# A change to a kernel

A Trainium2 kernel in raw Bass. Each change is traced through the code before it is run; then its result is given, and at the end why.

## The inputs

From the reference program:

~~~python
kernel_name = 'mk_xattn_seq_d2_seqx_r8_3f2e01'
~~~

The reference program's inputs, by name, type and shape:

~~~text
x: float32 [4, 256, 128]
ctx_768: float32 [4, 256, 96]
L0_xattn_Wq1: float32 [128, 1024]
L0_xattn_Wk1: float32 [128, 1024]
L0_xattn_Wv1: float32 [128, 1024]
L0_xattn_Wo1: float32 [1024, 128]
L0_xattn_bo1: float32 [128]
L0_xattn_Wq2: float32 [128, 1024]
L0_xattn_Wk2: float32 [96, 1024]
L0_xattn_Wv2: float32 [96, 1024]
L0_xattn_Wo2: float32 [1024, 128]
L0_xattn_bo2: float32 [128]
L0_xattn_Wp: float32 [128, 1024]
L0_xattn_bp: float32 [1024]
L0_xattn_W2: float32 [512, 128]
L0_xattn_b2: float32 [128]
L0_xattn_g1: float32 [128]
L0_xattn_be1: float32 [128]
L0_xattn_g2: float32 [128]
L0_xattn_be2: float32 [128]
L0_xattn_g3: float32 [128]
L0_xattn_be3: float32 [128]
L1_xattn_ln1_g: float32 [128]
L1_xattn_ln1_b: float32 [128]
L1_xattn_ln2_g: float32 [128]
L1_xattn_ln2_b: float32 [128]
L1_xattn_ln3_g: float32 [128]
L1_xattn_ln3_b: float32 [128]
L1_xattn_q1_w: float32 [128, 128]
L1_xattn_k1_w: float32 [128, 128]
L1_xattn_v1_w: float32 [128, 128]
L1_xattn_o1_w: float32 [128, 128]
L1_xattn_o1_b: float32 [128]
L1_xattn_q2_w: float32 [128, 128]
L1_xattn_k2_w: float32 [128, 96]
L1_xattn_v2_w: float32 [128, 96]
L1_xattn_o2_w: float32 [128, 128]
L1_xattn_o2_b: float32 [128]
L1_xattn_ff1_w: float32 [1024, 128]
L1_xattn_ff1_b: float32 [1024]
L1_xattn_ff2_w: float32 [128, 512]
L1_xattn_ff2_b: float32 [128]
~~~

## The kernel

This version passes the check below. Parts that the changes do not touch are left out, as marked.

~~~python
from contextlib import ExitStack
import numpy as np
import concourse.bass as bass
from concourse import mybir
F32 = mybir.dt.float32
F32R = mybir.dt.float32r
ALU = mybir.AluOpType
ACT = mybir.ActivationFunctionType
AX = mybir.AxisListType
NB, T, D, C, H = 4, 256, 128, 96, 16
DH0, DH1 = 64, 8
NCH = 4
EPS = 1e-5
LEVELS = 255.0
ROUND = 12582912.0
NS, NG, NP, RING = 3, 3, 6, 12
UNITS = 4 * NB
PAIRS = H // 2
L1W = ["q1", "k1", "v1", "o1", "q2", "o2", "k2", "v2"]
FULL = 6
SPLIT = {"q1": 0, "k1": 1, "q2": 2, "k2": 3}
def make_plan():
    plan = []
    def merge(main, side):
        n = max(len(main), 1)
        items = [(8.0 * i / n, 0, i, s) for i, s in enumerate(main)]
        items += [(pos, 1, i, s) for i, (pos, s) in enumerate(side)]
        plan.extend(s for *_, s in sorted(items, key=lambda x: x[:3]))
    def attention_inputs(u, side):
        if u >= UNITS:
            return
        if u < 8:
            for m in range(4):
                side += [(0.45 + 2 * m, ("k", u, m)), (0.95 + 2 * m, ("q", u, m))]
            side += [(2 * (i // 4) + (2.1, 2.7, 3.2, 3.5)[i % 4], ("smax", u, i)) for i in range(12)]
            side.append((5.95, ("mT", u, 0)))
            side += [(4.3, ("v", u, 0)), (6.3, ("v", u, 1))]
        elif u == 8:
            side += [(4.8 + 0.22 * i, ("smax", u, i)) for i in range(8)]
            side.append((6.7, ("mT", u, 0)))
            side.append((2.0, ("v", u, 0)))
        else:
            first, step = (1.8, 0.3) if u < 12 else (0.2, 0.43)
            side += [(first + step * i, ("smax", u, i)) for i in range(16)]
            side.append((first + step * 8.4, ("mT", u, 0)))
            side.append((first + step * 16.4, ("mT", u, 1)))
            side.append((1.0, ("v", u, 0)))
    def rest_of_inputs(u, side):
        if u <= 8:
            if u < 8:
                side += [((0.1, 0.7, 1.2, 1.5)[i % 4], ("smax", u, i)) for i in range(12, 16)]
            else:
                side += [(0.1 + 0.25 * (i - 8), ("smax", u, i)) for i in range(8, 16)]
            side.append((1.8 if u < 8 else 2.2, ("mT", u, 1)))
        if u < 8:
            side += [(0.4, ("v", u, 2)), (2.5, ("v", u, 3))]
    plan += [("ln", 0, 0), ("wsplit", 0, 0), ("xh", 0, 0), ("wsplit", 0, 1), ("hT", 0, 0),
             ("kpad", 0, 0), ("q", 0, 0), ("k", 0, 0), ("q", 0, 1), ("k", 0, 1), ("wsplit", 0, 2)]
    plan += [("smax", 0, i) for i in range(8)]
    plan += [("v", 0, 0), ("mT", 0, 0), ("v", 0, 1), ("q", 0, 2), ("k", 0, 2), ("smax", 0, 8), ("st", 0, 0), ("q", 0, 3), ("k", 0, 3),
             ("smax", 0, 9), ("st", 0, 1), ("smax", 0, 10), ("smax", 0, 11)]
    for u in range(UNITS + 2):
        main, side = [], []
        if u < UNITS:
            for p in range(PAIRS):
                for jc in range(2):
                    if p + 1 < PAIRS:
                        main.append(("st", u, 2 * p + 2 + jc))
                    elif u + 1 < UNITS:
                        main.append(("st", u + 1, jc))
                if u < 8:
                    main.append(("pv", u, p))
                    if p % 2:
                        main.append(("L", u, p))
                elif p % 2:
                    main.append(("pv", u, p))
        if u < 3:
            side += [(0.0, ("ln", 0, u + 1)), (0.05, ("xh", 0, u + 1)), (0.1, ("hT", 0, u + 1))]
        rest_of_inputs(u, side)
        if u == 0:
            side += [(0.9, ("csplit", 0, 0)), (1.0, ("load", 1, 0))]
        if u == 1:
            side += [(1.2 + 2.0 * k, ("wsplit", 1, k)) for k in range(3)]
        if u == 2:
            side.append((1.0, ("load", 2, 0)))
        if u == 3:
            side += [(2.7, ("wsplit", 2, 0)), (2.8, ("load", 3, 0)), (5.0, ("qstat", 0, 0)), (6.5, ("qscal", 0, 0))]
        if u in (4, 5):
            side += [((0.2, 2.4, 5.7, 7.0)[k], ("qw", 0, 4 * (u - 4) + k)) for k in range(4)]
        if u == 5:
            side.append((7.8, ("qsplit", 0, 0)))
        if u == 7:
# ... lines 93 to 97 left out
        if u == 13:
            side.append((2.0, ("qsplit", 1, 0)))
        if 6 <= u <= 13:
            side.append((5.4 if u < 10 else 1.3, ("qk", u + 2, 0)))
        if u == 7:
            side += [(3.2, ("stack", 8, 0)), (7.1, ("stack", 8, 1)), (7.2, ("stack", 9, 2))]
        if 9 <= u <= 10:
            side.append((0.05, ("stack", u + 1, 2)))
        if 10 <= u <= 13:
            side.append((4.1, ("stack", u + 2, 0)))
        if 11 <= u <= 14:
            side.append((0.05, ("stack", u + 1, 1)))
        attention_inputs(u + 1, side)
        c = u - 1
        if 0 <= c < 8:
            side += [(0.3, ("rcp", c, 0)), (1.2, ("rread", c, 0)), (4.1, ("wo", c, 0))]
            k = 1 + c // 4
            side += [(4.5, ("ln", k, c % 4)), (4.9, ("xh", k, c % 4)), (5.3, ("hT", k, c % 4))]
        elif 8 <= c < UNITS:
            side += [(0.8, ("uT", c, 0)), (1.2, ("uT", c, 1)), (1.8, ("oT", c, 0)), (2.4, ("wo", c, 0))]
            k = 2 + c // 4
            side += [(2.7, ("ln", k, c % 4)), (3.5, ("xh", k, c % 4)), (4.3, ("hT", k, c % 4))]
        for layer, first in ((0, 6), (1, 14)):
            b = u - first
            if 0 <= b < NB:
                f = 4 * layer + b
                side += [(0.4 + 0.01 * c4, ("ff1", f, c4)) for c4 in range(NCH)] + [(1.6, ("ff2", f, 0))]
                if layer == 0:
                    at = 1.9 if u < 9 else 3.7
                    side += [(at, ("ln", 3, b)), (at + 0.7, ("xh", 3, b)), (at + 1.4, ("hT", 3, b))]
                else:
                    side.append((3.1, ("out", b, 0)))
        merge(main, side)
    return plan
GENERAL = {"q", "k", "smax", "mT", "v", "wo", "hT", "ff1", "ff2", "qk", "uT", "oT"}
def build(nc, x_in, ctx_in, w3_in, wo_in, wp_in, w2_in, l1_in, ff1_in, ff2_in, cols_in, rows_in, out):
    plan = make_plan()
    order, uses, n_of = {}, {}, {}
    in_bank, turn, last_denominators = [0] * (NG + 1), 0, 1
    for s in plan:
        order[s] = n_of.get(s[0], 0)
# ... lines 139 to 148 left out
    with ctx:
        def sb(name, shape, dt=F32, scope=ctx):
            return scope.enter_context(nc.sbuf_tensor(name, shape, dt))
        def sem(name):
            return ctx.enter_context(nc.semaphore(name))
# ... lines 154 to 160 left out
        QS, KS = [Q1, Q2], [K1, K2]
        V = sb("v", [D, 2, H * DH0])
        Pr = [sb(f"p{i}", [D, 2 * T]) for i in range(NP)]
        U = sb("u", [D, RING, T])
        R = sb("r", [D, PAIRS, T])
        Rc = sb("r_rows", [D, T])
        Wo = [sb(f"wo{a}", [D, PAIRS, D]) for a in range(2)]
        stage = sb("stage", [D, 3, 1024])
# ... lines 169 to 172 left out
        cols = sb("cols", [D, 12 + 16])
# ... lines 174 to 177 left out
        lsel = sb("l_select", [D, 4, 32])
# ... lines 179 to 185 left out
        W3 = [[sb("wqkv0_hi", [D, 3, 1024], F32R, early), sb("wqkv0_lo", [D, 3, 1024], F32R, early)]]
        early.close()
        Wf = [[sb("wp_hi", [D, 1024], F32R), sb("wp_lo", [D, 1024], F32R)]]
# ... lines 189 to 193 left out
        QKh = gT[:, 0:2, :].rearrange("p a b -> p (a b)").bitcast(F32R)
        QKl = gT[:, 2:4, :].rearrange("p a b -> p (a b)").bitcast(F32R)
# ... lines 196 to 202 left out
        on = sb("o_norm", [D, 2, D])
        oT = sb("o_t", [D, T])
        r_dram = [nc.dram_tensor(f"r_scratch{i}", [H, T], F32).ap() for i in range(2)]
        qk_dram = [nc.dram_tensor(f"qk_scratch{i}", [2, D, 2 * T], F32).ap() for i in range(2)]
        pad_dram = nc.dram_tensor("pad_scratch", [2, 1, H, T], F32).ap()
        ps = [ctx.enter_context(nc.psum_tensor(f"bank{i}", [D, 512], F32)) for i in range(8)]
        SB, UB, LB, GB = ps[0:NS], ps[NS], ps[NS + 1], ps[NS + 2:8] + [ps[NS + 1]]
        g_ready = [sem(f"g_ready{i}") for i in range(NG + 1)]
        g_free = [sem(f"g_free{i}") for i in range(NG + 1)]
        hi_done = sem("hi_done")
        st_done = sem("st_done")
        exp_done = sem("exp_done")
        p_used = sem("p_used")
        u_ready, u_free = sem("u_ready"), sem("u_free")
        r_done = sem("r_done")
        r_put = sem("r_put")
# ... lines 219 to 226 left out
        consts = sem("consts")
        q_padded, k_padded = sem("q_padded"), sem("k_padded")
        loaded = [sem(f"loaded{i}") for i in range(5)]
        x_in_sem = sem("x_in")
        misc_in = sem("misc_in")
        wo_loaded = sem("wo_loaded")
        c_in = sem("c_in")
        c_split = sem("c_split")
        w_hi, w_lo = sem("w_hi"), sem("w_lo")
        qk_put = sem("qk_put")
        stacked = [[sem(f"stacked{i}{j}") for j in range(2)] for i in range(2)]
        zeroed = sem("zeroed")
# ... lines 239 to 246 left out
        def filled(eng, s):
            k, n = uses[s]
            eng.wait_ge(g_ready[k], n + 1)
        def emptied(eng, s):
            k, n = uses[s]
            eng.wait_ge(g_free[k], n + 1)
        def st_four(eng, u, m):
            eng.wait_ge(st_done, 16 * u + 4 * (m + 1))
        def st_half(eng, u, half):
            eng.wait_ge(st_done, 16 * u + 8 * (half + 1))
        def st_through(eng, u):
            eng.wait_ge(st_done, 16 * (u + 1))
# ... lines 259 to 264 left out
        def u_index(u, p):
            return 8 * u + p if u < 8 else 64 + 4 * (u - 8) + p // 2
        def u_end(u):
            return 8 * (u + 1) if u < 8 else 64 + 4 * (u - 7)
        def unit_of(idx):
            return idx // 8 if idx < 64 else 8 + (idx - 64) // 4
        def released(eng, n):
            if n < 128:
                eng.wait_ge(p_used, n // 4 + 1)
            else:
                eng.wait_ge(u_ready, 64 + (n - 128) // 4 + 1)
        def wait_stacked(eng, u, half):
            k = half if ("stack", u, 0) in order else 1
            done = sum(1 for s in plan if s[0] == "stack" and s[1] <= u and (s[1] - u) % 2 == 0 and (s[2] > 0) == k)
            eng.wait_ge(stacked[u % 2][k], 128 * done)
        def kdim(a):
            return D if a % 2 == 0 else C
        def heads(m, odd):
            return slice(4 * m + odd, 4 * m + odd + 3, 2)
        ROWS = [slice(0, 64), slice(64, 128)]
        def view3(ap, n):
            return ap.rearrange("p (a b) -> p a b", a=n)
        block = ctx.enter_context(nc.Block())
        @block.sync
        def _(sp):
            def load_attn(a):
                for k in range(3):
                    r = D if k == 0 else kdim(a)
                    sp.dma_start(stage[0:r, k, :], w3_in[a][k]).then_inc(loaded[a], 16)
            sp.dma_start(x[:, 0:2, :], x_in[:, 0:2, :]).then_inc(x_in_sem, 16)
            load_attn(0)
            sp.dma_start(cols[:, :], cols_in).then_inc(misc_in, 16)
            sp.dma_start(rows[:, :, :], rows_in.partition_broadcast(D)).then_inc(misc_in, 16)
            sp.dma_start(x[:, 2:8, :], x_in[:, 2:8, :]).then_inc(misc_in, 16)
            sp.dma_start(R[0:C, 0:4, :].rearrange("p a b -> p (a b)"), ctx_in).then_inc(c_in, 16)
            for a in range(2):
                sp.dma_start(Wo[a][:, :, :], wo_in[a]).then_inc(wo_loaded, 16)
            for s in plan:
                name, u, i = s
                if name == "load":
                    if u == 1:
                        sp.wait_ge(w_lo, 3)
                        load_attn(1)
                    elif u == 2:
                        sp.wait_ge(w_lo, 6)
                        sp.dma_start(stage[:, 0, :], wp_in).then_inc(loaded[2], 16)
                        sp.dma_start(W2[0][:, :, :], w2_in).then_inc(loaded[2], 16)
                    elif u == 3:
                        filled(sp, ("k", 3, 3))
                        filled(sp, ("v", 3, 3))
                        sp.dma_start(L1[:, 0:FULL, :], l1_in[0]).then_inc(loaded[3], 16)
                        sp.dma_start(L1[0:C, FULL:8, :], l1_in[1]).then_inc(loaded[3], 16)
                    elif u == 4:
                        filled(sp, ("k", 7, 3))
                        filled(sp, ("v", 7, 3))
                        sp.wait_ge(w_lo, 7)
                        sp.dma_start(F1, ff1_in).then_inc(loaded[4], 16)
                        sp.dma_start(W2[1][:, :, :], ff2_in).then_inc(loaded[4], 16)
                        sp.dma_start(cf[:, :], ctx_in).then_inc(loaded[4], 16)
                elif name == "kpad":
                    sp.wait_ge(k_padded, 1)
# ... lines 326 to 373 left out
                elif name == "qk":
                    emptied(sp, s)
                    if order[s] >= 2:
                        for half in range(2):
                            wait_stacked(sp, u - 2, half)
                    sp.dma_start(qk_dram[u % 2][0], QKh[:, :].bitcast(F32)).then_inc(qk_put, 16)
                    sp.dma_start(qk_dram[u % 2][1], QKl[:, :].bitcast(F32)).then_inc(qk_put, 16)
                elif name == "stack":
                    sp.wait_ge(qk_put, 32 * (order[("qk", u, 0)] + 1))
                    if i == 0:
                        st_half(sp, max(u - 2, 7), 0)
                    else:
                        st_through(sp, max(u - 2, 7))
                    hs = (slice(0, 8), slice(8, 16), slice(0, 16))[i]
                    if u in (8, 9):
                        sp.wait_ge(pad_put, 64)
                        sp.dma_start(KS[u % 2][32:C, hs, :].bitcast(F32),
                                     pad_dram[0][:, hs, :].partition_broadcast(C - 32)).then_inc(padded[i], 16)
                        sp.dma_start(KS[u % 2][C:C + 1, hs, :].bitcast(F32), pad_dram[1][:, hs, :]).then_inc(padded[i], 16)
                    sc = qk_dram[u % 2].rearrange("s (h d) i -> s d h i", d=DH1)
                    for t in range(4):
                        sp.dma_start(QS[u % 2][8 * t:8 * t + 8, hs, :].bitcast(F32), sc[t // 2][:, hs, 0:T])\
                          .then_inc(stacked[u % 2][i > 0], 16)
                        sp.dma_start(KS[u % 2][8 * t:8 * t + 8, hs, :].bitcast(F32), sc[t % 2][:, hs, T:2 * T])\
                          .then_inc(stacked[u % 2][i > 0], 16)
                elif name == "out":
                    emptied(sp, ("ff2", 4 + u, 0))
                    sp.dma_start(out[:, 2 * u:2 * u + 2, :], x[:, 2 * u:2 * u + 2, :]).then_inc(out_done, 16)
            sp.wait_ge(out_done, 16 * NB)
        @block.gpsimd
        def _(g):
            chain, zeroes, quantized = [0], [0], [0]
            def link(ins):
                ins.then_inc(pool, 1)
                chain[0] += 1
                g.wait_ge(pool, chain[0])
# ... lines 410 to 419 left out
            def quantize(w, j):
                r, n = w.shape
                sc = lambda k: qs[0:r, k, j:j + 1]
                t = stage[0:r, 1, 0:n]
                link(g.tensor_scalar(t, w, sc(8), ROUND, ALU.mult, ALU.add))
                link(g.tensor_scalar(t, t, -ROUND, sc(3), ALU.add, ALU.max))
                link(g.tensor_scalar(t, t, sc(4), sc(2), ALU.min, ALU.mult))
                link(g.tensor_tensor(t, t, w, ALU.subtract))
                g.tensor_tensor(w, w, t, ALU.add).then_inc(q_quant, 1)
                g.wait_ge(q_quant, quantized[0] + 1)
                quantized[0] += 1
            for s in plan:
                name, u, i = s
                if name == "rread":
                    g.wait_ge(r_got, 32 * (u + 1))
                    g.wait_ge(u_free, u_end(u))
                    for half in range(2):
# ... lines 437 to 446 left out
                elif name == "xh":
                    g.wait_ge(ln_applied, order[s] + 1)
                    if order[s] == 0:
                        g.wait_ge(misc_in, 48)
                    for t in range(2):
                        ins = g.tensor_tensor(x[:, 2 * i + t, :], x[:, 2 * i + t, :], rows[:, u, :], ALU.add)
                        if t == 0:
# ... lines 454 to 456 left out
                elif name == "kpad":
                    for odd in range(2):
                        rest, hs = ROWS[1 - odd], slice(odd, H, 2)
                        link(g.memset(K2[rest, hs, :].bitcast(F32), 0.0))
                        g.memset(K2[rest.start:rest.start + 1, hs, :].bitcast(F32), 1.0).then_inc(k_padded, 1)
                        g.wait_ge(k_padded, odd + 1)
                elif name == "qstat":
# ... lines 464 to 473 left out
                        quantize(W2[1][:, i - 8, :], 1)
                elif name == "v" and u in (8, 9):
                    if u == 8:
                        g.wait_ge(w_lo, 2)
                    else:
                        g.wait_ge(u_ready, u_end(7))
                    w = V1[u % 2]
                    link(g.memset(w[:, :, :, DH1:32], 0.0))
                    g.memset(w[:, :, :, DH1:DH1 + 1], 1.0).then_inc(zeroed, 1)
                    zeroes[0] += 1
                    g.wait_ge(zeroed, zeroes[0])
        @block.scalar
        def _(act):
            for s in plan:
                name, u, i = s
                if name in GENERAL:
                    bank = GB[uses[s][0]]
                    free = g_free[uses[s][0]]
                if name == "wsplit":
                    act.wait_ge(loaded[u], 48 if u < 2 else 32)
                    if u < 2:
                        rk = D if i == 0 else kdim(u)
                        dst, src = W3[u][0][0:rk, i, :], stage[0:rk, i, :]
                    else:
                        filled(act, ("k", 3, 3))
                        filled(act, ("v", 3, 3))
                        dst, src = Wf[0][0][:, :], stage[:, 0, :]
                    act.activation(dst, src, ACT.Copy).then_inc(w_hi, 1)
                elif name in ("q", "k"):
                    filled(act, s)
# ... lines 504 to 528 left out
                elif name == "st":
# ... lines 530 to 533 left out
                    act.activation(Pr[n % NP][:, :], SB[n % NS][:, :], ACT.Exp,
                                   scale=float(DH0 if u < 8 else DH1) ** -0.5).then_inc(exp_done, 1)
                elif name == "pv":
                    n = u_index(u, i)
                    act.wait_ge(u_ready, n + 1)
                    if n >= RING:
                        w = unit_of(n - RING)
                        filled(act, ("wo", w, 0) if w < 8 else ("uT", w, 1))
                    act.activation(U[:, n % RING, :], UB[:, 0:T], ACT.Copy).then_inc(u_free, 1)
                elif name == "hT":
                    filled(act, s)
                    if order[s] == 0:
                        act.wait_ge(misc_in, 48)
                    act.activation(hh[:, i, :], bank[:, 0:T], ACT.Identity, bias=cols[:, 2 * u + 1:2 * u + 2],
                                   scale=cols[:, 2 * u:2 * u + 1]).then_inc(hi_done, 1)
                elif name == "ff1":
                    filled(act, s)
# ... lines 551 to 556 left out
                elif name == "qk":
                    filled(act, s)
                    if order[s] >= 1:
                        act.wait_ge(qk_put, 32 * order[s])
                    if order[s] < NB:
                        filled(act, ("ff2", order[s], 0))
                    act.activation(QKh[:, :], bank[:, :], ACT.Copy).then_inc(hi_done, 1)
                elif name == "oT":
                    filled(act, s)
# ... lines 566 to 569 left out
        def _(v):
            chain = [0]
            def link(ins):
                ins.then_inc(dve, 1)
                chain[0] += 1
                v.wait_ge(dve, chain[0])
# ... lines 576 to 578 left out
            for s in plan:
# ... lines 580 to 583 left out
                if name == "csplit":
                    v.wait_ge(c_in, 16)
                    raw = R[0:C, 0:4, :].rearrange("p a b -> p (a b)")
                    v.tensor_copy(chi[:, :], raw).then_inc(c_split, 1)
                    v.wait_ge(c_split, 1)
                    v.tensor_tensor(clo[:, :], raw, chi[:, :].bitcast(F32), ALU.subtract).then_inc(c_split, 1)
                elif name == "wsplit":
                    v.wait_ge(w_hi, order[s] + 1)
                    if u < 2:
                        rk = D if i == 0 else kdim(u)
                        dst, src = [W3[u][k][0:rk, i, :] for k in range(2)], stage[0:rk, i, :]
                    else:
                        dst, src = [Wf[0][k][:, :] for k in range(2)], stage[:, 0, :]
                    v.tensor_tensor(dst[1], src, dst[0].bitcast(F32), ALU.subtract).then_inc(w_lo, 1)
                elif name in ("q", "k"):
                    if u >= 1:
                        st_four(v, u - 1, i)
# ... lines 601 to 627 left out
                elif name == "wo":
                    filled(v, s)
                    b = u % 4
                    v.wait_ge(xb_done, order[("xh", [0, 1, 3, 4][u // 4], b)] + 1)
                    v.tensor_tensor(x[:, 2 * b:2 * b + 2, :], view3(bank[:, 0:T], 2), x[:, 2 * b:2 * b + 2, :],
                                    ALU.add).then_inc(free, 1)
                elif name == "ff2":
                    filled(v, s)
                    b = u % 4
                    v.wait_ge(xb_done, order[("xh", 2 + 3 * (u // 4), b)] + 1)
                    v.tensor_tensor(x[:, 2 * b:2 * b + 2, :], view3(bank[:, 0:T], 2), x[:, 2 * b:2 * b + 2, :],
                                    ALU.add).then_inc(free, 1)
                elif name == "ln":
                    if u == 0:
                        v.wait_ge(x_in_sem, 16) if i == 0 else v.wait_ge(misc_in, 48)
                    elif u == 3:
                        emptied(v, ("ff2", i, 0))
                    else:
# ... lines 646 to 665 left out
                elif name == "hT":
# ... lines 667 to 671 left out
                    v.tensor_scalar(dst, bank[:, 0:T], cols[:, 2 * u:2 * u + 1], cols[:, 2 * u + 1:2 * u + 2],
                                    ALU.mult, ALU.add).then_inc(free, 1)
                    emptied(v, s)
                    v.tensor_tensor(hl[:, i, :], dst, hh[:, i, :].bitcast(F32), ALU.subtract).then_inc(h_split, 1)
                elif name == "ff1":
                    v.wait_ge(hi_done, hi_count[s])
                    layer = u // 4
                    if u >= 1:
                        filled(v, ("ff2", u - 1, 0))
                        v.wait_ge(qk_put, 32 * (u if u < NB else 2 * NB))
                    v.scalar_tensor_tensor(gT[:, i, :], bank[:, T:2 * T], cols[:, 12 + 8 * layer + i:13 + 8 * layer + i],
                                           gl[:, i % 2, :], ALU.add, ALU.mult).then_inc(free, 1)
                elif name == "qk":
                    v.wait_ge(hi_done, hi_count[s])
                    if order[s] >= 1:
                        v.wait_ge(qk_put, 32 * order[s])
                    if order[s] < NB:
                        filled(v, ("ff2", order[s], 0))
                    v.tensor_tensor(QKl[:, :], bank[:, :], QKh[:, :].bitcast(F32), ALU.subtract).then_inc(free, 1)
                elif name == "uT":
                    filled(v, s)
# ... lines 693 to 735 left out
        def _(pe):
            def claim(s):
                k, n = uses[s]
                if n:
                    pe.wait_ge(g_free[k], n)
                elif k == NG:
                    pe.wait_ge(r_done, 8)
                return GB[k]
            def three(dst, w, m, k, start=True, stop=True):
                pe.matmul(dst, w[0], m[0], start=start, stop=False, skip_group_check=True)
                pe.matmul(dst, w[1], m[0], start=False, stop=False, skip_group_check=True)
                return pe.matmul(dst, w[0], m[1], start=False, stop=stop, skip_group_check=True)
            pe.wait_ge(consts, 1)
            for s in plan:
# ... lines 750 to 753 left out
                if name in ("q", "k"):
                    a, b = u // 4, u % 4
                    j = 0 if name == "q" else 1
                    of_ctx = a == 1 and name == "k"
                    pe.wait_ge(w_lo, order[("wsplit", a, j)] + 1)
                    if of_ctx:
                        pe.wait_ge(c_split, 2)
                        src = [chi[:, b * T:b * T + T], clo[:, b * T:b * T + T]]
                    else:
                        pe.wait_ge(h_split, order[("hT", a, b)] + 1)
                        src = [hh[:, b, :], hl[:, b, :]]
                    rk = C if of_ctx else D
# ... lines 766 to 791 left out
                elif name == "v":
                    b = u % 4
                    if u < 8:
                        a, dk, half, jc = u // 4, kdim(u // 4), i // 2, i % 2
                        pe.wait_ge(w_lo, order[("wsplit", a, 2)] + 1)
                        at = b * T + jc * D
                        if a == 0:
                            pe.wait_ge(h_split, order[("hT", 0, b)] + 1)
                            keys = [w[:, b, jc * D:jc * D + D] for w in (hh, hl)]
                        else:
# ... lines 802 to 840 left out
                elif name == "pv":
# ... lines 842 to 855 left out
                    else:
                        emptied(pe, ("v", u, 0))
                        pe.wait_ge(zeroed, 1 if u == 8 else 2)
                        for jc in range(2):
                            for c in range(4):
                                h = 4 * (i // 2) + c
                                pr = Pr[order[("st", u, 2 * (h // 2) + jc)] % NP]
                                ins = pe.matmul(bank[32 * c:32 * c + 32, 0:T], V1[u % 2][:, jc, h, :],
                                                pr[:, (h % 2) * T:(h % 2) * T + T], start=(jc == 0), stop=(jc == 1),
                                                tile_position=(0, 32 * c))
                    ins.then_inc(u_ready, 1)
                elif name == "L":
                    k = i // 2
                    if k == 0 and u >= 1:
                        pe.wait_ge(r_done, u)
                    for jc in range(2):
                        for c in range(4):
                            h = 4 * k + c
                            pr = Pr[order[("st", u, 2 * (h // 2) + jc)] % NP]
                            ins = pe.matmul(LB[32 * c:32 * c + 32, 0:T], lsel[:, k, :], pr[:, (h % 2) * T:(h % 2) * T + T],
                                            start=(k == 0 and jc == 0), stop=(k == 3 and jc == 1),
                                            tile_position=(0, 32 * c))
                    ins.then_inc(p_used, 1)
                elif name == "wo":
                    if u < 8:
# ... lines 881 to 898 left out
                elif name == "ff1":
                    layer, b = u // 4, u % 4
                    pe.wait_ge(h_split, order[("hT", 2 + 3 * layer, b)] + 1)
                    if layer == 0:
                        pe.wait_ge(w_lo, 7)
                    else:
                        pe.wait_ge(q_split, 2)
                    for half, ch in ((0, NCH + i), (1, i)):
# ... lines 907 to 909 left out
                elif name == "ff2":
                    layer = u // 4
                    emptied(pe, ("ff1", u, NCH - 1))
                    if layer == 0:
                        pe.wait_ge(loaded[2], 32)
                    else:
                        pe.wait_ge(q_quant, 20)
# ... lines 917 to 943 left out
def kernel(**inputs):
# ... lines 945 to 967 left out
    t = {n: nc.dram_tensor("in_" + n, w.shape, F32, kind="ExternalInput").ap() for n, w in arrays.items()}
    out = nc.dram_tensor("out", (D, 2 * NB, D), F32, kind="ExternalOutput").ap()
# ... lines 970 to 976 left out
~~~

## The check

Each version is built for the chip and then run in the instruction-level simulator with its race detector on. The run must end, and the outputs must be finite and agree with the reference within bounds. A version can fail by a data race, a semaphore race, a deadlock, NaN or inf, wrong values, a read of memory that it has not written, or a refusal by the build. The simulator fills memory that was never written with NaN and refuses most reads of bytes that still belong to an earlier tile. The race detector takes semaphore waits and drains, with what follows from them, as order. Queue order serves between TensorE's matmuls and transposes, except in the row-tile case below; on another engine it does not order a compute instruction's write after an earlier compute instruction's read, whatever the distance. It also counts as data races, when nothing orders them, two engines on one PSUM bank and 32-partition quadrant, reads included; two matmuls from different row tiles of one tiling mode into one bank and quadrant; and two Pool instructions in which different Q7 cores both read or both write the same 16 partitions, the cores being counted from each operand's start partition. A wait on an engine's compute instruction covers its earlier compute instructions. Most reads of SBUF or PSUM bytes last written under another tensor's name are refused, padding included.

## Change 1, to the kernel above

~~~diff
--- before.py
+++ after.py
@@ -36,30 +36,30 @@
             side.append((5.95, ("mT", u, 0)))
             side += [(4.3, ("v", u, 0)), (6.3, ("v", u, 1))]
         elif u == 8:
-            side += [(4.8 + 0.22 * i, ("smax", u, i)) for i in range(8)]
-            side.append((6.7, ("mT", u, 0)))
+            side += [(4.4 + 0.2 * i, ("smax", u, i)) for i in range(8)]
+            side.append((6.1, ("mT", u, 0)))
             side.append((2.0, ("v", u, 0)))
         else:
-            first, step = (1.8, 0.3) if u < 12 else (0.2, 0.43)
+            first, step = {9: (2.4, 0.25), 10: (1.0, 0.38)}.get(u, (0.2, 0.43))
             side += [(first + step * i, ("smax", u, i)) for i in range(16)]
-            side.append((first + step * 8.4, ("mT", u, 0)))
-            side.append((first + step * 16.4, ("mT", u, 1)))
+            side.append((max(4.6, first + step * 9), ("mT", u, 0)))
+            side.append((7.9, ("mT", u, 1)))
             side.append((1.0, ("v", u, 0)))
     def rest_of_inputs(u, side):
         if u <= 8:
             if u < 8:
                 side += [((0.1, 0.7, 1.2, 1.5)[i % 4], ("smax", u, i)) for i in range(12, 16)]
             else:
-                side += [(0.1 + 0.25 * (i - 8), ("smax", u, i)) for i in range(8, 16)]
-            side.append((1.8 if u < 8 else 2.2, ("mT", u, 1)))
+                side += [(1.0 + 0.15 * (i - 8), ("smax", u, i)) for i in range(8, 16)]
+            side.append((1.8 if u < 8 else 2.3, ("mT", u, 1)))
         if u < 8:
             side += [(0.4, ("v", u, 2)), (2.5, ("v", u, 3))]
-    plan += [("ln", 0, 0), ("wsplit", 0, 0), ("xh", 0, 0), ("wsplit", 0, 1), ("hT", 0, 0),
-             ("kpad", 0, 0), ("q", 0, 0), ("k", 0, 0), ("q", 0, 1), ("k", 0, 1), ("wsplit", 0, 2)]
-    plan += [("smax", 0, i) for i in range(8)]
-    plan += [("v", 0, 0), ("mT", 0, 0), ("v", 0, 1), ("q", 0, 2), ("k", 0, 2), ("smax", 0, 8), ("st", 0, 0), ("q", 0, 3), ("k", 0, 3),
-             ("smax", 0, 9), ("st", 0, 1), ("smax", 0, 10), ("smax", 0, 11)]
-    for u in range(UNITS + 2):
+    plan += [("ln", 0, 0), ("wsplit", 0, 1), ("xh", 0, 0), ("wsplit", 0, 0), ("hT", 0, 0), ("kpad", 0, 0)]
+    plan += [("k", 0, 0), ("q", 0, 0), ("k", 0, 1), ("q", 0, 1), ("wsplit", 0, 2), ("ln", 0, 1), ("k", 0, 2), ("q", 0, 2)]
+    plan += [("smax", 0, i) for i in range(4)] + [("xh", 0, 1), ("v", 0, 0)]
+    plan += [("smax", 0, i) for i in range(4, 8)] + [("mT", 0, 0), ("hT", 0, 1), ("k", 0, 3), ("q", 0, 3), ("v", 0, 1)]
+    plan += [("smax", 0, 8), ("smax", 0, 9), ("st", 0, 0), ("smax", 0, 10), ("st", 0, 1), ("smax", 0, 11)]
+    for u in range(UNITS + 1):
         main, side = [], []
         if u < UNITS:
             for p in range(PAIRS):
@@ -68,25 +68,29 @@
                         main.append(("st", u, 2 * p + 2 + jc))
                     elif u + 1 < UNITS:
                         main.append(("st", u + 1, jc))
+                if p == 0 and 1 <= u <= 8:
+                    main.append(("L", u - 1, PAIRS - 1))
+                elif p % 2 == 0 and 1 <= p and u < 8:
+                    main.append(("L", u, p - 1))
                 if u < 8:
                     main.append(("pv", u, p))
-                    if p % 2:
-                        main.append(("L", u, p))
                 elif p % 2:
                     main.append(("pv", u, p))
-        if u < 3:
-            side += [(0.0, ("ln", 0, u + 1)), (0.05, ("xh", 0, u + 1)), (0.1, ("hT", 0, u + 1))]
+        if u < 2:
+            side += [(2.7, ("ln", 0, u + 2)), (3.6, ("xh", 0, u + 2)), (4.7, ("hT", 0, u + 2))]
         rest_of_inputs(u, side)
         if u == 0:
-            side += [(0.9, ("csplit", 0, 0)), (1.0, ("load", 1, 0))]
+            side += [(0.9, ("csplit", 0, 0)), (2.0, ("load", 1, 0))]
         if u == 1:
             side += [(1.2 + 2.0 * k, ("wsplit", 1, k)) for k in range(3)]
         if u == 2:
-            side.append((1.0, ("load", 2, 0)))
+            side.append((2.0, ("load", 2, 0)))
         if u == 3:
-            side += [(2.7, ("wsplit", 2, 0)), (2.8, ("load", 3, 0)), (5.0, ("qstat", 0, 0)), (6.5, ("qscal", 0, 0))]
+            side += [(2.7, ("wsplit", 2, 0)), (2.8, ("load", 3, 0)), (6.3, ("qstat", 0, 0))]
+        if u == 4:
+            side.append((0.1, ("qscal", 0, 0)))
         if u in (4, 5):
-            side += [((0.2, 2.4, 5.7, 7.0)[k], ("qw", 0, 4 * (u - 4) + k)) for k in range(4)]
+            side += [((0.4, 2.4, 5.7, 7.0)[k], ("qw", 0, 4 * (u - 4) + k)) for k in range(4)]
         if u == 5:
             side.append((7.8, ("qsplit", 0, 0)))
         if u == 7:
@@ -98,35 +102,34 @@
         if u == 13:
             side.append((2.0, ("qsplit", 1, 0)))
         if 6 <= u <= 13:
-            side.append((5.4 if u < 10 else 1.3, ("qk", u + 2, 0)))
+            side.append((5.4 if u < 8 else 4.2 if u < 10 else 1.3, ("qk", u + 2, 0)))
         if u == 7:
-            side += [(3.2, ("stack", 8, 0)), (7.1, ("stack", 8, 1)), (7.2, ("stack", 9, 2))]
-        if 9 <= u <= 10:
-            side.append((0.05, ("stack", u + 1, 2)))
-        if 10 <= u <= 13:
-            side.append((4.1, ("stack", u + 2, 0)))
-        if 11 <= u <= 14:
+            side += [(3.2, ("stack", 8, 0)), (6.6, ("stack", 8, 1)), (6.7, ("stack", 9, 2))]
+        if 8 <= u <= 13:
+            side.append((5.0 if u < 10 else 4.1, ("stack", u + 2, 0)))
+        if 9 <= u <= 14:
             side.append((0.05, ("stack", u + 1, 1)))
         attention_inputs(u + 1, side)
         c = u - 1
         if 0 <= c < 8:
-            side += [(0.3, ("rcp", c, 0)), (1.2, ("rread", c, 0)), (4.1, ("wo", c, 0))]
+            side += [(0.7, ("rcp", c, 0)), (1.6, ("rread", c, 0)), (4.5, ("wo", c, 0))]
             k = 1 + c // 4
-            side += [(4.5, ("ln", k, c % 4)), (4.9, ("xh", k, c % 4)), (5.3, ("hT", k, c % 4))]
+            side += [(4.9, ("ln", k, c % 4)), (5.6, ("xh", k, c % 4)), (6.5, ("hT", k, c % 4))]
         elif 8 <= c < UNITS:
             side += [(0.8, ("uT", c, 0)), (1.2, ("uT", c, 1)), (1.8, ("oT", c, 0)), (2.4, ("wo", c, 0))]
             k = 2 + c // 4
-            side += [(2.7, ("ln", k, c % 4)), (3.5, ("xh", k, c % 4)), (4.3, ("hT", k, c % 4))]
-        for layer, first in ((0, 6), (1, 14)):
+            at = 3.5 if u == 9 else 2.7
+            side += [(at, ("ln", k, c % 4)), (at + 0.8, ("xh", k, c % 4)), (at + 2.0, ("hT", k, c % 4))]
+        for layer, first, start in ((0, 6, 0.4), (1, 13, 5.4)):
             b = u - first
             if 0 <= b < NB:
                 f = 4 * layer + b
-                side += [(0.4 + 0.01 * c4, ("ff1", f, c4)) for c4 in range(NCH)] + [(1.6, ("ff2", f, 0))]
+                side += [(start + 0.01 * c4, ("ff1", f, c4)) for c4 in range(NCH)] + [(start + 1.4, ("ff2", f, 0))]
                 if layer == 0:
-                    at = 1.9 if u < 9 else 3.7
-                    side += [(at, ("ln", 3, b)), (at + 0.7, ("xh", 3, b)), (at + 1.4, ("hT", 3, b))]
+                    at, gap = (2.1, 0.9) if u < 8 else (1.9, 0.7)
+                    side += [(at, ("ln", 3, b)), (at + gap, ("xh", 3, b)), (at + 2 * gap, ("hT", 3, b))]
                 else:
-                    side.append((3.1, ("out", b, 0)))
+                    side.append((7.7, ("out", b, 0)))
         merge(main, side)
     return plan
 GENERAL = {"q", "k", "smax", "mT", "v", "wo", "hT", "ff1", "ff2", "qk", "uT", "oT"}
@@ -203,7 +206,7 @@
         on = sb("o_norm", [D, 2, D])
         oT = sb("o_t", [D, T])
         r_dram = [nc.dram_tensor(f"r_scratch{i}", [H, T], F32).ap() for i in range(2)]
-        qk_dram = [nc.dram_tensor(f"qk_scratch{i}", [2, D, 2 * T], F32).ap() for i in range(2)]
+        qk_dram = [nc.dram_tensor(f"qk_scratch{i}", [2, 2, DH1, H, T], F32).ap() for i in range(2)]
         pad_dram = nc.dram_tensor("pad_scratch", [2, 1, H, T], F32).ap()
         ps = [ctx.enter_context(nc.psum_tensor(f"bank{i}", [D, 512], F32)) for i in range(8)]
         SB, UB, LB, GB = ps[0:NS], ps[NS], ps[NS + 1], ps[NS + 2:8] + [ps[NS + 1]]
@@ -212,6 +215,7 @@
         hi_done = sem("hi_done")
         st_done = sem("st_done")
         exp_done = sem("exp_done")
+        p_added = sem("p_added")
         p_used = sem("p_used")
         u_ready, u_free = sem("u_ready"), sem("u_free")
         r_done = sem("r_done")
@@ -227,12 +231,14 @@
         consts = sem("consts")
         q_padded, k_padded = sem("q_padded"), sem("k_padded")
         loaded = [sem(f"loaded{i}") for i in range(5)]
+        w3_loaded = [sem(f"w{n}_loaded") for n in "qkv"]
         x_in_sem = sem("x_in")
         misc_in = sem("misc_in")
+        cols_loaded = sem("cols_loaded")
         wo_loaded = sem("wo_loaded")
         c_in = sem("c_in")
         c_split = sem("c_split")
-        w_hi, w_lo = sem("w_hi"), sem("w_lo")
+        w_hi, w_lo = sem("w_hi"), [sem("w_lo_dve"), sem("w_lo_pool")]
         qk_put = sem("qk_put")
         stacked = [[sem(f"stacked{i}{j}") for j in range(2)] for i in range(2)]
         zeroed = sem("zeroed")
@@ -276,7 +282,7 @@
         def wait_stacked(eng, u, half):
             k = half if ("stack", u, 0) in order else 1
             done = sum(1 for s in plan if s[0] == "stack" and s[1] <= u and (s[1] - u) % 2 == 0 and (s[2] > 0) == k)
-            eng.wait_ge(stacked[u % 2][k], 128 * done)
+            eng.wait_ge(stacked[u % 2][k], 64 * done)
         def kdim(a):
             return D if a % 2 == 0 else C
         def heads(m, odd):
@@ -284,16 +290,28 @@
         ROWS = [slice(0, 64), slice(64, 128)]
         def view3(ap, n):
             return ap.rearrange("p (a b) -> p a b", a=n)
+        def split_weight(eng, s):
+            _, a, i = s
+            eng.wait_ge(w_hi, order[s] + 1)
+            if a < 2:
+                r = D if i == 0 else kdim(a)
+                hi, lo = (W3[a][k][0:r, i, :] for k in range(2))
+                src = stage[0:r, i, :]
+            else:
+                hi, lo, src = Wf[0][0][:, :], Wf[0][1][:, :], stage[:, 0, :]
+            eng.tensor_tensor(lo, src, hi.bitcast(F32), ALU.subtract).then_inc(w_lo[a > 0], 1)
+        def split_done(eng, s):
+            eng.wait_ge(w_lo[s[1] > 0], order[s] + 1 - 3 * (s[1] > 0))
         block = ctx.enter_context(nc.Block())
         @block.sync
         def _(sp):
             def load_attn(a):
-                for k in range(3):
+                for k in (1, 0, 2):
                     r = D if k == 0 else kdim(a)
-                    sp.dma_start(stage[0:r, k, :], w3_in[a][k]).then_inc(loaded[a], 16)
+                    sp.dma_start(stage[0:r, k, :], w3_in[a][k]).then_inc(w3_loaded[k], 16)
             sp.dma_start(x[:, 0:2, :], x_in[:, 0:2, :]).then_inc(x_in_sem, 16)
+            sp.dma_start(cols[:, :], cols_in).then_inc(cols_loaded, 16)
             load_attn(0)
-            sp.dma_start(cols[:, :], cols_in).then_inc(misc_in, 16)
             sp.dma_start(rows[:, :, :], rows_in.partition_broadcast(D)).then_inc(misc_in, 16)
             sp.dma_start(x[:, 2:8, :], x_in[:, 2:8, :]).then_inc(misc_in, 16)
             sp.dma_start(R[0:C, 0:4, :].rearrange("p a b -> p (a b)"), ctx_in).then_inc(c_in, 16)
@@ -303,10 +321,10 @@
                 name, u, i = s
                 if name == "load":
                     if u == 1:
-                        sp.wait_ge(w_lo, 3)
+                        sp.wait_ge(w_lo[0], 3)
                         load_attn(1)
                     elif u == 2:
-                        sp.wait_ge(w_lo, 6)
+                        sp.wait_ge(w_lo[1], 3)
                         sp.dma_start(stage[:, 0, :], wp_in).then_inc(loaded[2], 16)
                         sp.dma_start(W2[0][:, :, :], w2_in).then_inc(loaded[2], 16)
                     elif u == 3:
@@ -317,7 +335,7 @@
                     elif u == 4:
                         filled(sp, ("k", 7, 3))
                         filled(sp, ("v", 7, 3))
-                        sp.wait_ge(w_lo, 7)
+                        sp.wait_ge(w_lo[1], 4)
                         sp.dma_start(F1, ff1_in).then_inc(loaded[4], 16)
                         sp.dma_start(W2[1][:, :, :], ff2_in).then_inc(loaded[4], 16)
                         sp.dma_start(cf[:, :], ctx_in).then_inc(loaded[4], 16)
@@ -376,10 +394,12 @@
                     if order[s] >= 2:
                         for half in range(2):
                             wait_stacked(sp, u - 2, half)
-                    sp.dma_start(qk_dram[u % 2][0], QKh[:, :].bitcast(F32)).then_inc(qk_put, 16)
-                    sp.dma_start(qk_dram[u % 2][1], QKl[:, :].bitcast(F32)).then_inc(qk_put, 16)
+                    for w in range(2):
+                        for s_, part in enumerate((QKh, QKl)):
+                            sp.dma_start(qk_dram[u % 2][w, s_].rearrange("d h i -> h d i"),
+                                         part[:, w * T:w * T + T].bitcast(F32)).then_inc(qk_put, 16)
                 elif name == "stack":
-                    sp.wait_ge(qk_put, 32 * (order[("qk", u, 0)] + 1))
+                    sp.wait_ge(qk_put, 64 * (order[("qk", u, 0)] + 1))
                     if i == 0:
                         st_half(sp, max(u - 2, 7), 0)
                     else:
@@ -390,11 +410,13 @@
                         sp.dma_start(KS[u % 2][32:C, hs, :].bitcast(F32),
                                      pad_dram[0][:, hs, :].partition_broadcast(C - 32)).then_inc(padded[i], 16)
                         sp.dma_start(KS[u % 2][C:C + 1, hs, :].bitcast(F32), pad_dram[1][:, hs, :]).then_inc(padded[i], 16)
-                    sc = qk_dram[u % 2].rearrange("s (h d) i -> s d h i", d=DH1)
-                    for t in range(4):
-                        sp.dma_start(QS[u % 2][8 * t:8 * t + 8, hs, :].bitcast(F32), sc[t // 2][:, hs, 0:T])\
+                    for t in range(2):
+                        q16, k16 = (w[u % 2][16 * t:16 * t + 16, hs, :].bitcast(F32)
+                                    .rearrange("p h i -> p (h i)") for w in (QS, KS))
+                        part = qk_dram[u % 2][0, t, :, hs, :].rearrange("d h i -> d (h i)")
+                        sp.dma_start(q16, part.unsqueeze(0).to_broadcast([2, DH1, part.shape[1]]))\
                           .then_inc(stacked[u % 2][i > 0], 16)
-                        sp.dma_start(KS[u % 2][8 * t:8 * t + 8, hs, :].bitcast(F32), sc[t % 2][:, hs, T:2 * T])\
+                        sp.dma_start(k16, qk_dram[u % 2][1, :, :, hs, :].rearrange("s d h i -> s d (h i)"))\
                           .then_inc(stacked[u % 2][i > 0], 16)
                 elif name == "out":
                     emptied(sp, ("ff2", 4 + u, 0))
@@ -430,7 +452,15 @@
                 quantized[0] += 1
             for s in plan:
                 name, u, i = s
-                if name == "rread":
+                if name == "pv" and u < 8:
+                    g.wait_ge(u_ready, u_index(u, i) + 1)
+                    first, second = (Pr[order[("st", u, 2 * i + jc)] % NP][:, :] for jc in range(2))
+                    g.tensor_tensor(first, first, second, ALU.add).then_inc(p_added, 1)
+                    g.wait_ge(p_added, order[s] + 1)
+                elif name == "wsplit" and u > 0:
+                    split_weight(g, s)
+                    split_done(g, s)
+                elif name == "rread":
                     g.wait_ge(r_got, 32 * (u + 1))
                     g.wait_ge(u_free, u_end(u))
                     for half in range(2):
@@ -447,7 +477,7 @@
                 elif name == "xh":
                     g.wait_ge(ln_applied, order[s] + 1)
                     if order[s] == 0:
-                        g.wait_ge(misc_in, 48)
+                        g.wait_ge(misc_in, 32)
                     for t in range(2):
                         ins = g.tensor_tensor(x[:, 2 * i + t, :], x[:, 2 * i + t, :], rows[:, u, :], ALU.add)
                         if t == 0:
@@ -474,7 +504,7 @@
                         quantize(W2[1][:, i - 8, :], 1)
                 elif name == "v" and u in (8, 9):
                     if u == 8:
-                        g.wait_ge(w_lo, 2)
+                        g.wait_ge(w_lo[1], 3)
                     else:
                         g.wait_ge(u_ready, u_end(7))
                     w = V1[u % 2]
@@ -490,7 +520,10 @@
                     bank = GB[uses[s][0]]
                     free = g_free[uses[s][0]]
                 if name == "wsplit":
-                    act.wait_ge(loaded[u], 48 if u < 2 else 32)
+                    if u == 2:
+                        act.wait_ge(loaded[2], 32)
+                    else:
+                        act.wait_ge(w3_loaded[i], 16 * (u + 1))
                     if u < 2:
                         rk = D if i == 0 else kdim(u)
                         dst, src = W3[u][0][0:rk, i, :], stage[0:rk, i, :]
@@ -543,7 +576,7 @@
                 elif name == "hT":
                     filled(act, s)
                     if order[s] == 0:
-                        act.wait_ge(misc_in, 48)
+                        act.wait_ge(cols_loaded, 16)
                     act.activation(hh[:, i, :], bank[:, 0:T], ACT.Identity, bias=cols[:, 2 * u + 1:2 * u + 2],
                                    scale=cols[:, 2 * u:2 * u + 1]).then_inc(hi_done, 1)
                 elif name == "ff1":
@@ -557,7 +590,7 @@
                 elif name == "qk":
                     filled(act, s)
                     if order[s] >= 1:
-                        act.wait_ge(qk_put, 32 * order[s])
+                        act.wait_ge(qk_put, 64 * order[s])
                     if order[s] < NB:
                         filled(act, ("ff2", order[s], 0))
                     act.activation(QKh[:, :], bank[:, :], ACT.Copy).then_inc(hi_done, 1)
@@ -587,14 +620,8 @@
                     v.tensor_copy(chi[:, :], raw).then_inc(c_split, 1)
                     v.wait_ge(c_split, 1)
                     v.tensor_tensor(clo[:, :], raw, chi[:, :].bitcast(F32), ALU.subtract).then_inc(c_split, 1)
-                elif name == "wsplit":
-                    v.wait_ge(w_hi, order[s] + 1)
-                    if u < 2:
-                        rk = D if i == 0 else kdim(u)
-                        dst, src = [W3[u][k][0:rk, i, :] for k in range(2)], stage[0:rk, i, :]
-                    else:
-                        dst, src = [Wf[0][k][:, :] for k in range(2)], stage[:, 0, :]
-                    v.tensor_tensor(dst[1], src, dst[0].bitcast(F32), ALU.subtract).then_inc(w_lo, 1)
+                elif name == "wsplit" and u == 0:
+                    split_weight(v, s)
                 elif name in ("q", "k"):
                     if u >= 1:
                         st_four(v, u - 1, i)
@@ -639,7 +666,7 @@
                                     ALU.add).then_inc(free, 1)
                 elif name == "ln":
                     if u == 0:
-                        v.wait_ge(x_in_sem, 16) if i == 0 else v.wait_ge(misc_in, 48)
+                        v.wait_ge(x_in_sem, 16) if i == 0 else v.wait_ge(misc_in, 32)
                     elif u == 3:
                         emptied(v, ("ff2", i, 0))
                     else:
@@ -678,13 +705,13 @@
                     layer = u // 4
                     if u >= 1:
                         filled(v, ("ff2", u - 1, 0))
-                        v.wait_ge(qk_put, 32 * (u if u < NB else 2 * NB))
+                        v.wait_ge(qk_put, 64 * (u if u < NB else 2 * NB))
                     v.scalar_tensor_tensor(gT[:, i, :], bank[:, T:2 * T], cols[:, 12 + 8 * layer + i:13 + 8 * layer + i],
                                            gl[:, i % 2, :], ALU.add, ALU.mult).then_inc(free, 1)
                 elif name == "qk":
                     v.wait_ge(hi_done, hi_count[s])
                     if order[s] >= 1:
-                        v.wait_ge(qk_put, 32 * order[s])
+                        v.wait_ge(qk_put, 64 * order[s])
                     if order[s] < NB:
                         filled(v, ("ff2", order[s], 0))
                     v.tensor_tensor(QKl[:, :], bank[:, :], QKh[:, :].bitcast(F32), ALU.subtract).then_inc(free, 1)
@@ -755,7 +782,7 @@
                     a, b = u // 4, u % 4
                     j = 0 if name == "q" else 1
                     of_ctx = a == 1 and name == "k"
-                    pe.wait_ge(w_lo, order[("wsplit", a, j)] + 1)
+                    split_done(pe, ("wsplit", a, j))
                     if of_ctx:
                         pe.wait_ge(c_split, 2)
                         src = [chi[:, b * T:b * T + T], clo[:, b * T:b * T + T]]
@@ -793,7 +820,7 @@
                     b = u % 4
                     if u < 8:
                         a, dk, half, jc = u // 4, kdim(u // 4), i // 2, i % 2
-                        pe.wait_ge(w_lo, order[("wsplit", a, 2)] + 1)
+                        split_done(pe, ("wsplit", a, 2))
                         at = b * T + jc * D
                         if a == 0:
                             pe.wait_ge(h_split, order[("hT", 0, b)] + 1)
@@ -868,13 +895,12 @@
                     k = i // 2
                     if k == 0 and u >= 1:
                         pe.wait_ge(r_done, u)
-                    for jc in range(2):
-                        for c in range(4):
-                            h = 4 * k + c
-                            pr = Pr[order[("st", u, 2 * (h // 2) + jc)] % NP]
-                            ins = pe.matmul(LB[32 * c:32 * c + 32, 0:T], lsel[:, k, :], pr[:, (h % 2) * T:(h % 2) * T + T],
-                                            start=(k == 0 and jc == 0), stop=(k == 3 and jc == 1),
-                                            tile_position=(0, 32 * c))
+                    pe.wait_ge(p_added, 8 * u + i + 1)
+                    for c in range(4):
+                        h = 4 * k + c
+                        pr = Pr[order[("st", u, 2 * (h // 2))] % NP]
+                        ins = pe.matmul(LB[32 * c:32 * c + 32, 0:T], lsel[:, k, :], pr[:, (h % 2) * T:(h % 2) * T + T],
+                                        start=(k == 0), stop=(k == 3), tile_position=(0, 32 * c))
                     ins.then_inc(p_used, 1)
                 elif name == "wo":
                     if u < 8:
@@ -900,7 +926,7 @@
                     layer, b = u // 4, u % 4
                     pe.wait_ge(h_split, order[("hT", 2 + 3 * layer, b)] + 1)
                     if layer == 0:
-                        pe.wait_ge(w_lo, 7)
+                        split_done(pe, ("wsplit", 2, 0))
                     else:
                         pe.wait_ge(q_split, 2)
                     for half, ch in ((0, NCH + i), (1, i)):
~~~

### Trace

1. Hunks in order.
 - Plan: `smax`/`mT` positions; prologue reordered (k before q, `ln` 0,1 early); outer loop now `UNITS + 1`.
 - `L` moves: L(u-1,7) goes after the two `st` of p=0, L(u,p-1) after those of p=2,4,6. It was after `pv` at odd p.
 - `ln/xh/hT`, `load`, `qstat`, `qscal`, `qk`, `stack`, `rcp`, `wo`, `ff1`, `out` positions move; layer 1 ff starts at u=13.
 - `qk_dram` becomes [2,2,8,16,256]; 4 puts per qk, 4 DMAs per stack, counts 64.
 - New semaphores `p_added`, `w3_loaded`, `cols_loaded`, and `w_lo` as a pair (DVE, Pool); `misc_in` drops to 32.
 - Pool adds two `Pr` tiles in place per pair; `L` reads only the sum. Pool takes `wsplit` for u>0.

2. Weight semaphores. The order of `wsplit` is (0,1)=0, (0,0)=1, (0,2)=2, then (1,0..2)=3..5, (2,0)=6. `split_done` gives DVE 1,2,3 and Pool 1,2,3,4. `load` 1 waits `w_lo[0]` 3, `load` 2 waits Pool's 3, `load` 4 waits Pool's 4: each equals the number of splits that read `stage`. `w3_loaded[k]` reaches 16, then 32; the second DMA on it follows `w_lo[0]` 3, which follows all three activations and so their waits for 16. No two in-flight DMAs share it. `cols_loaded` has one DMA, 16; `misc_in` has two left (rows, x), 32.

3. qk scratch. Source row h*8+d matches `"d h i -> h d i"`, written at `[w, s]`, w=0 for Q and 1 for K. The old stack put Q rows as hi,hi,lo,lo and K rows as hi,lo,hi,lo in blocks of 8. New t=0: Q rows 0-15 are hi twice through the stride-0 source, K rows 0-15 are hi,lo; t=1: Q rows 16-31 lo twice, K hi,lo. The contents agree. The destination starts at partitions 0 and 16 with dim 0 as the partition, and only the DRAM side is multi-dimensional. Counts: 4 DMAs of 16 is 64 on both sides. Whether the builder accepts [16,8,T] against [128,T] is not shown.

4. Pool add. `g.wait_ge(u_ready, u_index(u, i) + 1)` puts PE's pv(u,i) reads of both tiles, and through them the exps that wrote the tiles, before the in-place add. `p_added` ends at 8u+i+1 after pv(u,i); `L` (i odd) waits exactly that, so both pairs i-1 and i are summed. L(0,1) waits 2, L(3,7) waits 32, L(7,7) waits 64: reachable. Both inputs and the output are SBUF and start at partition 0, so each Q7 core stays on its own partitions. The sum over jc is what the two removed matmuls accumulated.

5. The same tiles are reused by exp. `released(eng, n)` waits `p_used >= n//4 + 1`. The call site is in left-out lines 530 to 533, but `Pr` has NP=6 slots and exp n overwrites tile n-6. Could a wait for `L` now look ahead of its producer? Take p=2 of u=0: `main` holds st(0,6), st(0,7), L(0,1), pv(0,2). Exp 6 needs tile 0 released, p_used 1, which is L(0,1), later in the plan. PE can still reach it: st 7 writes SB[1], whose previous user is exp 4, and exp 4 needs no release. So a look-ahead of two `st` is tolerable only if, between st(0,6) and L(0,1), PE needs nothing from ScalarE that stands behind exp 6.

6. What lies in such windows? For u=1..7, `main` has 16 st + 8 pv + 4 L = 28 items, spacing 8/28=0.286. The windows are 0.0 to 0.571 (L(u-1,7)), 2.0 to 2.571, 4.0 to 4.571 and 6.0 to 6.571. At 4.0, for u=1..6: smax 4.1, v 4.3, k 4.45, wo 4.5, four bank claims on NG=3 banks. Under rotation `wo` takes the bank of the smax at 4.1. DVE code for smax is in left-out lines, so its release cannot be followed there. No verdict is taken from this window.

7. The window at 0.0 for u=6. Now `(0, 6, 0.4)` puts ff1(0, c4) at 0.40, 0.41, 0.42, 0.43, below 0.571. The plan around it is:
 - st(6,2) at 0.0
 - smax(6,12) at 0.1
 - st(6,3) at 0.286
 - v(6,2) at 0.4
 - ff1(0,0..3) at 0.40 to 0.43
 - k(7,0) at 0.45
 - L(5,7) at 0.571

 st(6,2) has order 16*6+2=98. Its exp writes Pr[98%6]=Pr[2], which held st order 92, that is st(5,12), heads 12 and 13. L(5,7) has k=3 and reads heads 12 to 15, the tile of st(5,12) included. `released` for 92 gives p_used >= 24. `L` instructions before L(5,7) number 5*4+3=23. So ScalarE stops at exp 98 until L(5,7) is done.

8. Can PE reach L(5,7)? It must issue four ff1 groups first, each with `claim`. GB has four entries, and entry NG is `ps[NS + 1]`, which is LB, still accumulating denominators; its first claim waits `r_done` 8, reached only after u=7. So three banks serve ff1, and by pigeonhole two of the four share one whatever the hidden allocator does. The later one waits `g_free[k]` for the earlier. That release is DVE's `scalar_tensor_tensor ... then_inc(free, 1)`, which stands behind `v.wait_ge(hi_done, hi_count[s])` and reads `gl`. The `hi_done` increment for ff1 is ScalarE's, in the `elif name == "ff1"` branch, whose loop follows plan order and so sits after the exp of st(6,2).

9. The cycle: PE at ff1(0,3), or earlier, waits for a bank; the bank waits for DVE; DVE waits for ScalarE's ff1 work; ScalarE sits at exp 98 waiting for p_used 24; that is L(5,7), behind ff1(0,3) in PE's stream. ScalarE's queue is strict FIFO by the Trainium skill's PSUM page, and a PE matmul does not pass an earlier one either. Is another path to p_used open? Only `L` increments it. Was it closed before? The old plan put L(5,7) after pv(5,7), at the end of unit 5, before any u=6 item. If ScalarE did not wait for release, exp 98 would overwrite a tile L(5,7) still reads, a race; `released` exists for this wait. It cannot stand on PE's side, since st(0,6) would then block its own L(0,1).

10. Remaining places, briefly. `stack` for u=10.. now has halves 0 and 1, and `wait_stacked` counts them per parity at 64 each. With first=13 the layer 1 blocks fall at u=13..16, inside `UNITS + 1`, and `out` 3 lies at u=16. Neither precedes u=6.

11. Weighing: steps 2 to 4 close, the DMA shapes in step 3 being the only doubt at build time. The cycle in step 9 is independent of timing and is met in unit 6, before any output is written. The forecast is a deadlock.

Verdict before the run: it deadlocks (chance of passing: 8 in 100).

### Result

The version deadlocked.

~~~text
DeadlockException: Deadlock detected!
simulate(): machine quiescent with 10 timeline(s) still parked — deadlock:
  Core 0: ACT waits for PE, PE waits for ACT.
  Core 0: ACT is stuck at I-1661 (Activation, kernel.py:567): p_used (Sem112) is 2 and must be >= 3. PE I-5699 (Matmult, kernel.py:902) would add 1, but comes 10 instructions after I-5688, where PE is stuck; 29 more instructions would add to it.
  Core 0: PE is stuck at I-5688 (EventSemaphore, just before kernel.py:772): g_free0 (Sem104) is 16 and must be >= 17. ACT I-1664 (Activation, kernel.py:546) would add 1, but comes 2 instructions after I-1661, where ACT is stuck; 134 more instructions would add to it.
  Core 0: SP is stuck at I-143 (EventSemaphore, just before kernel.py:390): g_free0 (Sem104) is 16 and must be >= 17. ACT I-1664 (Activation, kernel.py:546) would add 1, but comes 2 instructions after I-1661, where ACT is stuck; 134 more instructions would add to it.
  Core 0: PL is stuck at I-858 (TensorTensor, kernel.py:458): u_ready (Sem113) is 6 and must be >= 7. PE I-5713 (Matmult, kernel.py:881) would add 1, but comes 20 instructions after I-5688, where PE is stuck; 89 more instructions would add to it.
  Core 0: DVE is stuck
~~~

## Trying a fix

Step 9 names the same kind of cycle at a later place; unit 0 meets it first. ACT waits for `p_used` 3. `released` gives 3 for the tiles of orders 8 to 11, so this is likely the exp of `st` (0,14), reusing order 8. The third `L` is (0,5). With 27 main items, `st` (0,14) stands at 5.93 and `L` (0,5) at 6.52; `mT` 5.95, `smax` 6.1, `v` 6.3 and `k` 6.45 lie between. They need four claims of three banks. PE waits for `g_free0` 17, which ACT adds two instructions beyond its stop. The moved `L` lines open such a window at every even pair. One repair is to keep side items out between the first `st` and `L`. Grouping them in `merge` cures all windows and keeps both `st` ahead of `L` to cover the Pool add. The DVE part of the message is cut.

~~~diff
--- before.py
+++ after.py
@@ -24,5 +24,9 @@
     def merge(main, side):
         n = max(len(main), 1)
-        items = [(8.0 * i / n, 0, i, s) for i, s in enumerate(main)]
+        at = list(range(len(main)))
+        for i, s in enumerate(main):
+            if s[0] == "L":
+                at[i - 1] = at[i] = i - 2
+        items = [(8.0 * at[i] / n, 0, i, s) for i, s in enumerate(main)]
         items += [(pos, 1, i, s) for i, (pos, s) in enumerate(side)]
         plan.extend(s for *_, s in sorted(items, key=lambda x: x[:3]))
~~~

PE now issues `st`, `st`, `L` with no bank claim between them. The second `st` needs an exp three orders back, whose release is already issued, and the Pool add follows an earlier `pv`. No `st` moves later, so the `st_four` waits keep their producers in front. `L` only moves earlier, and `L` (u,1) still follows `rcp` of the previous unit. No count or space changes. The risk is a fault in later units, behind left-out waits, that this deadlock hid. Chance of passing: 73 in 100.

The patched version passed the check.

The pass confirms that the deadlock is gone; no run isolates single windows, and the patched version was not run on a chip. The patch cures the fault: wherever an `L` stands in the main list, the two `st` before it and that `L` now stand together, with no claim between. Which items hold the three banks, and the exp's own wait for `p_used`, stand in left-out lines; the message gives the waits, their counts and the engines that would add to them. It gives up side items inside those groups, where PE may wait for `p_added` instead. The printed plan shows no further such place.

## Why change 1 failed

The deciding rule comes from the code's waits plus in-order queues: an exp may wait for an `L` behind it in the plan only if PE can reach that `L` without waiting, directly or through another engine, for ScalarE work that stands behind that exp. Before the change each `L` stood directly after `pv` at odd p, ahead of the `st` whose exps reuse its tiles, so the release never depended on later claims. The Trainium skill's PSUM page gives ScalarE strict FIFO and matmuls in program order, so a chip would hang too.

The trace in hindsight. The forecast of a deadlock is right and the cause is right in kind; the place is not the first one. Step 9 decided it: an exp waits for an `L` that stands behind a bank claim which ScalarE must free.

Step 11 is false in "is met in unit 6": the run stopped in unit 0, at `p_used` 2. Step 6 tabulated windows only "For u=1..7" and so missed unit 0's.

The numbers of step 7 recount: order 98, tile 92, `p_used` 24, 23 earlier `L`. The unit 6 cycle itself was not reached. The patched version does not have it: L(5,7) still follows st(6,2), but only st(6,3) stands between, and the four `ff1` claims come after.

Steps 5, 8 and 9 leaned on left-out lines for where exp waits and ff1 signals; the message confirms the wait on ACT. Step 3's doubt about DMA shapes is settled: the build accepted them.

To carry over. When a plan edit moves the instruction that releases a ring slot behind later producers, list for every unit, the first included, the waits, bank claims among them, that the releasing engine meets between the producer that needs the slot and the release, and check whether any of them needs, directly or through another engine, later work of the engine that is waiting for the slot.
